# Token-normalisation and convolution chunks rescheduled across the early sort stages and the transposing passes, with the Pool requantise constants rewritten as additions

A Trainium2 kernel in raw Bass, reviewed for correctness before it was run.

## The reference

~~~python
import numpy as np
import jax
import jax.numpy as jnp
def _softmax(x, axis=-1):
    return jax.nn.softmax(x, axis=axis)
def _gelu(x):
    return jax.nn.gelu(x, approximate=True)
def _silu(x):
    return jax.nn.silu(x)
def _sigmoid(x):
    return jax.nn.sigmoid(x)
def _layernorm(x, axis=-1, eps=1e-05):
    m = jnp.mean(x, axis=axis, keepdims=True)
    v = jnp.var(x, axis=axis, keepdims=True)
    return (x - m) / jnp.sqrt(v + eps)
def _scatter_add(tgt, idx, src, axis=0):
    return tgt.at[idx].add(src)
def _segment_sum(src, seg, n):
    return jax.ops.segment_sum(src, seg, n)
kernel_name = 'mk_metaformer_d1_conv_nchw256_r4_a9059a'
def setup_inputs(seed: int=0):
    np.random.seed(seed)
    _w = jnp.asarray
    def _rec_inputs():
        import jax
        import jax.numpy as jnp
        _gk = jax.random.key(seed)
        x = -0.5108 + 73.9 * jax.random.normal(jax.random.fold_in(_gk, 1), (32, 64, 16, 16), jnp.float32)
        return x
    x = _rec_inputs()
    def _L0_conv_setup():
        import jax, jax.numpy as jnp
        import numpy as np
        INT32_MIN = -2147483648.0
        INT32_MAX = 2147483647.0
        def _ste_trunc(x):
            return x + jax.lax.stop_gradient(jnp.trunc(x) - x)
        def _ste_wrap16(x):
            return x + jax.lax.stop_gradient((x + 32768.0) % 65536.0 - 32768.0 - x)
        key = jax.random.key(seed)
        k1, k2, k3, k4, k5 = jax.random.split(key, 5)
        B, C, H, W = (32, 64, 16, 16)
        x = jax.random.randint(k1, (B, C, H, W), -32, 32).astype(jnp.float32)
        weight = jax.random.randint(k2, (C, 1, 3, 3), -127, 32).astype(jnp.float32)
        bias = jax.random.randint(k3, (C,), -8192, 8192).astype(jnp.float32)
        scl_in = jax.random.randint(k4, (C,), 1, 15000).astype(jnp.float32)
        srarh_shift = jax.random.randint(k5, (C,), 0, 16).astype(jnp.float32)
        return {'x': x, 'weight': weight, 'bias': bias, 'scl_in': scl_in, 'srarh_shift': srarh_shift, 'zp': 32, 'upper': 255, 'pad_fill': 0.0}
    _L0_conv_all = _L0_conv_setup()
    _L0_conv_in = {k: v for k, v in _L0_conv_all.items() if k in ('weight', 'bias', 'scl_in', 'srarh_shift', 'pad_fill')}
    del _L0_conv_all
    def _L0_ffn_setup():
        import jax, jax.numpy as jnp
        import numpy as np
        B, N, D = (16, 1024, 64)
        NUM_EXPERTS, TOP_K, HEADS = (4, 2, 4)
        N_EDGES = 262144
        LN_EPS = 1e-05
        def _layernorm(x, g, b):
            mu = x.mean(-1, keepdims=True)
            var = ((x - mu) ** 2).mean(-1, keepdims=True)
            return (x - mu) * jax.lax.rsqrt(var + LN_EPS) * g + b
        def _forward(x, edge_index, W_gat, att_src, att_dst, b_gat, ln_gamma, ln_beta, W1, b1, W2, b2):
            Bc, Nc, Dc = x.shape
            M = Bc * Nc
            x_flat = x.reshape(M, Dc)
            h = (x_flat @ W_gat).reshape(M, HEADS, NUM_EXPERTS)
            loops = jnp.arange(M, dtype=edge_index.dtype)
            src = jnp.concatenate([edge_index[0], loops])
            dst = jnp.concatenate([edge_index[1], loops])
            a_src = (h * att_src).sum(-1)
            a_dst = (h * att_dst).sum(-1)
            e = jax.nn.leaky_relu(a_src[src] + a_dst[dst], negative_slope=0.2)
            e_max = jax.ops.segment_max(e, dst, num_segments=M)
            ee = jnp.exp(e - e_max[dst])
            denom = jax.ops.segment_sum(ee, dst, num_segments=M)
            alpha = ee / (denom[dst] + 1e-16)
            msg = h[src] * alpha[:, :, None]
            agg = jax.ops.segment_sum(msg, dst, num_segments=M).reshape(M, HEADS * NUM_EXPERTS) + b_gat
            scores = _layernorm(agg, ln_gamma, ln_beta).reshape(M, HEADS, NUM_EXPERTS).mean(1)
            scores = scores.reshape(Bc, Nc, NUM_EXPERTS)
            topk_s, topk_i = jax.lax.top_k(scores, TOP_K)
            w = jax.nn.softmax(topk_s, axis=-1)
            out = jnp.zeros_like(x)
            for ei in range(NUM_EXPERTS):
                g = jnp.where(topk_i == ei, w, 0.0).sum(-1)
                hh = jax.nn.gelu(x @ W1[ei] + b1[ei], approximate=False)
                out = out + g[..., None] * (hh @ W2[ei] + b2[ei])
            return out
        key = jax.random.key(seed)
        ks = jax.random.split(key, 8)
        s = 0.05
        return {'x': jax.random.normal(ks[0], (B, N, D), jnp.float32), 'W_gat': jax.random.normal(ks[1], (D, HEADS * NUM_EXPERTS), jnp.float32) * s, 'att_src': jax.random.normal(ks[2], (HEADS, NUM_EXPERTS), jnp.float32) * s, 'att_dst': jax.random.normal(ks[3], (HEADS, NUM_EXPERTS), jnp.float32) * s, 'b_gat': jnp.zeros((HEADS * NUM_EXPERTS,), jnp.float32), 'ln_gamma': jnp.ones((HEADS * NUM_EXPERTS,), jnp.float32), 'ln_beta': jnp.zeros((HEADS * NUM_EXPERTS,), jnp.float32), 'W1': jax.random.normal(ks[4], (NUM_EXPERTS, D, 2 * D), jnp.float32) * s, 'b1': jnp.zeros((NUM_EXPERTS, 2 * D), jnp.float32), 'W2': jax.random.normal(ks[5], (NUM_EXPERTS, 2 * D, D), jnp.float32) * s, 'b2': jnp.zeros((NUM_EXPERTS, D), jnp.float32), 'edge_index': jax.random.randint(ks[6], (2, N_EDGES), 0, B * N, jnp.int32)}
    _L0_ffn_all = _L0_ffn_setup()
    _L0_ffn_in = {k: v for k, v in _L0_ffn_all.items() if k in ('W_gat', 'att_src', 'att_dst', 'b_gat', 'ln_gamma', 'ln_beta', 'W1', 'b1', 'W2', 'b2', 'edge_index')}
    del _L0_ffn_all
    return {'x': x, 'L0_conv_weight': _L0_conv_in['weight'], 'L0_conv_bias': _L0_conv_in['bias'], 'L0_conv_scl_in': _L0_conv_in['scl_in'], 'L0_conv_srarh_shift': _L0_conv_in['srarh_shift'], 'L0_conv_pad_fill': _L0_conv_in['pad_fill'], 'L0_ffn_W_gat': _L0_ffn_in['W_gat'], 'L0_ffn_att_src': _L0_ffn_in['att_src'], 'L0_ffn_att_dst': _L0_ffn_in['att_dst'], 'L0_ffn_b_gat': _L0_ffn_in['b_gat'], 'L0_ffn_ln_gamma': _L0_ffn_in['ln_gamma'], 'L0_ffn_ln_beta': _L0_ffn_in['ln_beta'], 'L0_ffn_W1': _L0_ffn_in['W1'], 'L0_ffn_b1': _L0_ffn_in['b1'], 'L0_ffn_W2': _L0_ffn_in['W2'], 'L0_ffn_b2': _L0_ffn_in['b2'], 'L0_ffn_edge_index': _L0_ffn_in['edge_index']}
def reference(x, L0_conv_weight, L0_conv_bias, L0_conv_scl_in, L0_conv_srarh_shift, L0_conv_pad_fill, L0_ffn_W_gat, L0_ffn_att_src, L0_ffn_att_dst, L0_ffn_b_gat, L0_ffn_ln_gamma, L0_ffn_ln_beta, L0_ffn_W1, L0_ffn_b1, L0_ffn_W2, L0_ffn_b2, L0_ffn_edge_index):
    import jax
    import jax.numpy as jnp
    def _L0_conv_ref(x, weight, bias, scl_in, srarh_shift, zp, upper, pad_fill):
        import jax, jax.numpy as jnp
        import numpy as np
        INT32_MIN = -2147483648.0
        INT32_MAX = 2147483647.0
        def _ste_trunc(x):
            return x + jax.lax.stop_gradient(jnp.trunc(x) - x)
        def _ste_wrap16(x):
            return x + jax.lax.stop_gradient((x + 32768.0) % 65536.0 - 32768.0 - x)
        C = weight.shape[0]
        xp = jnp.pad(x, ((0, 0), (0, 0), (1, 1), (1, 1)), constant_values=pad_fill)
        acc = jax.lax.conv_general_dilated(xp, weight, window_strides=(1, 1), padding='VALID', dimension_numbers=('NCHW', 'OIHW', 'NCHW'), feature_group_count=C)
        acc = acc + bias[None, :, None, None]
        acc = _ste_wrap16(acc)
        prod = acc * scl_in[None, :, None, None]
        shifted = jnp.clip(prod * 2.0, INT32_MIN, INT32_MAX)
        mq = _ste_trunc(shifted / 65536.0)
        sh = srarh_shift[None, :, None, None]
        half = jnp.where(sh > 0, 2.0 ** (sh - 1.0), 0.0)
        rounded = _ste_trunc((mq + half) / 2.0 ** sh)
        return jnp.clip(rounded, 0.0, float(upper)) - zp
    def _L0_ffn_ref(x, W_gat, att_src, att_dst, b_gat, ln_gamma, ln_beta, W1, b1, W2, b2, edge_index):
        import jax, jax.numpy as jnp
        import numpy as np
        B, N, D = (16, 1024, 64)
        NUM_EXPERTS, TOP_K, HEADS = (4, 2, 4)
        N_EDGES = 262144
        LN_EPS = 1e-05
        def _layernorm(x, g, b):
            mu = x.mean(-1, keepdims=True)
            var = ((x - mu) ** 2).mean(-1, keepdims=True)
            return (x - mu) * jax.lax.rsqrt(var + LN_EPS) * g + b
        def _forward(x, edge_index, W_gat, att_src, att_dst, b_gat, ln_gamma, ln_beta, W1, b1, W2, b2):
            Bc, Nc, Dc = x.shape
            M = Bc * Nc
            x_flat = x.reshape(M, Dc)
            h = (x_flat @ W_gat).reshape(M, HEADS, NUM_EXPERTS)
            loops = jnp.arange(M, dtype=edge_index.dtype)
            src = jnp.concatenate([edge_index[0], loops])
            dst = jnp.concatenate([edge_index[1], loops])
            a_src = (h * att_src).sum(-1)
            a_dst = (h * att_dst).sum(-1)
            e = jax.nn.leaky_relu(a_src[src] + a_dst[dst], negative_slope=0.2)
            e_max = jax.ops.segment_max(e, dst, num_segments=M)
            ee = jnp.exp(e - e_max[dst])
            denom = jax.ops.segment_sum(ee, dst, num_segments=M)
            alpha = ee / (denom[dst] + 1e-16)
            msg = h[src] * alpha[:, :, None]
            agg = jax.ops.segment_sum(msg, dst, num_segments=M).reshape(M, HEADS * NUM_EXPERTS) + b_gat
            scores = _layernorm(agg, ln_gamma, ln_beta).reshape(M, HEADS, NUM_EXPERTS).mean(1)
            scores = scores.reshape(Bc, Nc, NUM_EXPERTS)
            topk_s, topk_i = jax.lax.top_k(scores, TOP_K)
            w = jax.nn.softmax(topk_s, axis=-1)
            out = jnp.zeros_like(x)
            for ei in range(NUM_EXPERTS):
                g = jnp.where(topk_i == ei, w, 0.0).sum(-1)
                hh = jax.nn.gelu(x @ W1[ei] + b1[ei], approximate=False)
                out = out + g[..., None] * (hh @ W2[ei] + b2[ei])
            return out
        return _forward(x, edge_index, W_gat, att_src, att_dst, b_gat, ln_gamma, ln_beta, W1, b1, W2, b2)
    def _gn(v, G=32, eps=1e-05):
        B_, C_, H_, W_ = v.shape
        g = v.reshape(B_, G, C_ // G, H_, W_)
        m = jnp.mean(g, axis=(2, 3, 4), keepdims=True)
        s = jnp.var(g, axis=(2, 3, 4), keepdims=True)
        return ((g - m) / jnp.sqrt(s + eps)).reshape(v.shape)
    def _ln_c(v, eps=1e-06):
        m = jnp.mean(v, axis=1, keepdims=True)
        s = jnp.var(v, axis=1, keepdims=True)
        return (v - m) / jnp.sqrt(s + eps)
    def _ln_t(v, eps=1e-05):
        m = jnp.mean(v, axis=-1, keepdims=True)
        s = jnp.var(v, axis=-1, keepdims=True)
        return (v - m) / jnp.sqrt(s + eps)
    def _to_tokens(v):
        B_, C_, H_, W_ = v.shape
        return v.reshape(B_, C_, H_ * W_).transpose(0, 2, 1)
    def _from_tokens(t, like):
        B_, C_, H_, W_ = like.shape
        return t.transpose(0, 2, 1).reshape(B_, C_, H_, W_)
    x = x + _L0_conv_ref(_ln_c(x), L0_conv_weight, L0_conv_bias, L0_conv_scl_in, L0_conv_srarh_shift, 32, 255, L0_conv_pad_fill)
    t = _to_tokens(x)
    t = t + _L0_ffn_ref(_ln_t(t), L0_ffn_W_gat, L0_ffn_att_src, L0_ffn_att_dst, L0_ffn_b_gat, L0_ffn_ln_gamma, L0_ffn_ln_beta, L0_ffn_W1, L0_ffn_b1, L0_ffn_W2, L0_ffn_b2, L0_ffn_edge_index)
    x = _from_tokens(t, x)
    return x
_drawn_inputs = setup_inputs
def setup_inputs(seed=0):
    import zlib
    import numpy as np
    out = dict(_drawn_inputs(seed))
    spreads = {'L0_ffn_b_gat': (0.0, 2.0),
     'L0_ffn_ln_gamma': (1.0, 0.6),
     'L0_ffn_ln_beta': (0.0, 0.8),
     'L0_ffn_b1': (0.0, 2.0),
     'L0_ffn_b2': (0.0, 2.0)}
    factors = {'L0_ffn_W_gat': 8.0,
     'L0_ffn_att_src': 8.0,
     'L0_ffn_att_dst': 8.0,
     'L0_ffn_W1': 8.0,
     'L0_ffn_W2': 8.0}
    for name, (base, spread) in spreads.items():
        noise = np.random.default_rng([zlib.crc32(name.encode()), seed]).standard_normal(out[name].shape)
        drawn = base * np.exp(spread * noise) if base else spread * noise
        out[name] = jnp.asarray(drawn.astype(out[name].dtype))
    for name, factor in factors.items():
        out[name] = (out[name] * factor).astype(out[name].dtype)
    return out
~~~

## The kernel before

This version passed the check below.

Parts that the change does not touch are left out, as marked.

~~~python
import concourse.bass as bass
from concourse import mybir
from contextlib import ExitStack
F32 = mybir.dt.float32
I32 = mybir.dt.int32
ALU = mybir.AluOpType
ACT = mybir.ActivationFunctionType
AX = mybir.AxisListType
P = 128
B, C, S = 32, 64, 256
SIDE = 16
NODES = B * S
EDGES = 262144
COLS = EDGES // P
TILES = NODES // P
HALF = B // 2
TOK = HALF * S
CH = 512
NCH = TOK // CH
PAIRS = TOK // P
HEADS, EXP = 4, 4
HE = HEADS * EXP
HID = 2 * C
SRC_BITS = 13
KEY_ONE = 0x20000000
ROW = HE + HEADS
ST = HEADS + HEADS + HE
TC = 32
PAIRW = 2 * TC
NPAIR = COLS // PAIRW
BLK = 64
NBLK = COLS // BLK
EARLY = 12
NSAMP = NBLK - 1
SROW = NSAMP + 2
GROUP = 8
NGROUP = TILES // GROUP + 1
DROPPED = 9000.0
KEY_END = 2.0 ** -55
BIG = 1.0e30
MAGIC = 12582912.0
FAR = 1 << 20
LN1_EPS, LN2_EPS, LN3_EPS = 1e-6, 1e-5, 1e-5
SLOPE = 0.2
LOG_COLS = 11
LOG_EDGES = 18
def build(nc, A, out):
    ctx = ExitStack()
    with ctx:
        def sb(name, shape, dt=F32):
            return ctx.enter_context(nc.sbuf_tensor(name, shape, dt))
        def sem(name):
            return ctx.enter_context(nc.semaphore(name))
        def dram(name, shape, dt=F32):
            return nc.dram_tensor(name, shape, dt).ap()
        keys_d = dram("keys_d", [P, COLS], I32)
        dests_d = dram("dests_d", [P, COLS])
        rows_d = dram("rows_d", [NODES, ROW])
        adst_d = dram("adst_d", [NODES, HEADS])
        heads_d = dram("heads_d", [EDGES, HEADS])
        state_d = dram("state_d", [EDGES, ST])
        carry_d = dram("carry_d", [NODES, ST])
        x_sb = sb("x_sb", [P, TOK])
        ln2 = sb("ln2", [P, TOK])
        experts = sb("experts", [P, PAIRS, EXP, P])
        ex_flat = experts[:, :, :, :].rearrange("p a e c -> p (a e c)")
        centred = ex_flat[:, 0:TOK]
        square, qb, qc, square2 = (ex_flat[:, 3 * TOK + n * CH:3 * TOK + (n + 1) * CH] for n in range(4))
        qa = [ex_flat[:, TOK + n * CH:TOK + (n + 1) * CH] for n in range(2)]
        SP_ = SIDE + 2
        pad0, padn = 3 * TOK + 5 * CH, 2 * SP_ * SP_
        padded = [ex_flat[:, pad0 + n * padn:pad0 + (n + 1) * padn]
                  .rearrange("p (b r c) -> p b r c", b=2, r=SP_) for n in range(2)]
        LEVELS_T = list(range(LOG_COLS + 1, LOG_EDGES + 1))
        PASSES = 2 * len(LEVELS_T)
        MOVES, at = [], LOG_COLS * (LOG_COLS + 1) // 2 % 2
        for level in LEVELS_T:
            MOVES.append((at, 1 - at, None))
            at = (1 - at + level - LOG_COLS) % 2
            MOVES.append((at, 1 - at, level - LOG_COLS if level < LOG_EDGES else None))
            at = (1 - at + LOG_COLS) % 2
        SORTED = at
        keys = [sb("keys0", [P, COLS]), sb("keys1", [P, COLS])]
        sources = sb("sources", [P, COLS + PAIRW], I32)
        same = sb("same", [P, COLS])
        times = sb("times", [P, COLS])
        work = sb("work", [P, 4096])
        column = work[:, 0:COLS].bitcast(I32)
        nodes1k = work[:, COLS:COLS + GROUP * P].bitcast(I32)
        found = sb("found", [P, TILES + 1, BLK])
        found_flat = found[:, :, :].rearrange("p t b -> p (t b)")
        index = [sb("index0", [P, TC], I32), sb("index1", [P, TC], I32)]
        gathered = [sb("gath0", [P, TC, ROW]), sb("gath1", [P, TC, ROW])]
        state = [sb("state0", [P, TC, ST]), sb("state1", [P, TC, ST])]
# ... lines 95 to 138 left out
        dfirst = sb("dfirst", [P, HEADS])
        hidden = [state[n][:, :, :].rearrange("p t s -> p (t s)")[:, 0:CH] for n in range(2)]
        ident = sb("ident", [P, P])
        blockmean = sb("blockmean", [P, P])
# ... lines 143 to 165 left out
        psum = [ctx.enter_context(nc.psum_tensor(f"ps{n}", [P, 512], F32)) for n in range(8)]
# ... lines 167 to 183 left out
        CHN = HEADS * (1 + EXP)
# ... lines 185 to 202 left out
        def _(sp):
# ... lines 204 to 210 left out
            for h in range(2):
                rows = slice(h * C, (h + 1) * C)
                sp.dma_start(w3[rows, :], A["weight"].rearrange("c a i j -> c (a i j)")).then_inc(s["conv_in"], 16)
                for n, name in enumerate(("bias", "scl_in", "srarh_shift")):
                    sp.dma_start(chan[rows, n:n + 1], A[name].rearrange("(c a) -> c a", a=1)).then_inc(s["chan_in"], 16)
            sp.dma_start(pad_i[:, :], A["pad"].bitcast(I32).rearrange("(a n) -> a n", a=1).broadcast_to([P, 2])) \
              .then_inc(s["pad_in"], 16)
# ... lines 218 to 271 left out
            sp.dma_start(carried, carry_d.rearrange("(t p) s -> p t s", p=P)).then_inc(s["carry_in"], 16)
            for c in range(NCH):
                sp.wait_ge(s["final"], c + 1)
                for h in range(2):
                    sp.dma_start(out[h * HALF + 2 * c:h * HALF + 2 * c + 2].rearrange("b c i j -> c b (i j)"),
                                 x_sb[h * C:(h + 1) * C, c * CH:(c + 1) * CH].rearrange("p (b s) -> p b s", b=2)) \
                      .then_inc(s["out_done"], 16)
            sp.wait_ge(s["out_done"], 16 * 2 * NCH)
        @block.gpsimd
        def _(pool):
# ... lines 282 to 302 left out
            settle(pool.memset(blockmean[0:C, 0:C], 1.0 / C))
            settle(pool.memset(blockmean[C:P, C:P], 1.0 / C))
            settle(pool.memset(shift2[0:1, P - 1:P], 1.0))
            settle(pool.affine_select(out=ident[:, :], in_=ident[:, :], compare_op=ALU.not_equal, fill=1.0, base=0,
                                      pattern=[[-1, P]], channel_multiplier=1))
            settle(pool.affine_select(out=shift1[:, :], in_=shift1[:, :], compare_op=ALU.not_equal, fill=1.0, base=-1,
                                      pattern=[[-1, P]], channel_multiplier=1))
            pool.tensor_tensor(centring[:, :], ident[:, :], blockmean[:, :], ALU.subtract).then_inc(s["made"], 1)
            pool.wait_ge(s["conv_in"], 32)
            pool.wait_ge(s["made"], 1)
            for k in range(9):
                pool.tensor_scalar(taps[:, k, :], ident[:, :], w3[:, k:k + 1], None, ALU.mult).then_inc(s["taps_made"], 1)
                pool.wait_ge(s["taps_made"], k + 1)
            settle(pool.memset(neutral, 0.0))
            pool.memset(neutral.rearrange("p (t s) -> p t s", s=ST)[:, :, 0:HEADS], -BIG).then_inc(s["neutral_ready"], 1)
            pool.wait_ge(s["neutral_ready"], 1)
            half_b, inv_b = half_s[:, 0:1], pow_i[:, 1:2].bitcast(F32)
            def round_down(value):
                settle(pool.tensor_scalar(qb, value, MAGIC, MAGIC, ALU.add, ALU.subtract))
                settle(pool.tensor_tensor(qc, value, qb, ALU.subtract))
                settle(pool.tensor_scalar(qc, qc, 0.0, None, ALU.is_lt))
                settle(pool.tensor_tensor(qb, qb, qc, ALU.subtract))
            def requantise(c):
                cs = slice(c * CH, (c + 1) * CH)
                a = qa[c % 2]
                pool.wait_ge(s["acc_out"], c + 1)
                settle(pool.tensor_scalar(a, a, 32768.0, 2.0 ** -16, ALU.add, ALU.mult))
                round_down(a)
                settle(pool.tensor_tensor(a, a, qb, ALU.subtract))
                settle(pool.tensor_scalar(a, a, 65536.0, 32768.0, ALU.mult, ALU.subtract))
                settle(pool.tensor_scalar(a, a, chan[:, 1:2], 2.0 ** -15, ALU.mult, ALU.mult))
                settle(pool.tensor_scalar(a, a, 32768.0, 0.0, ALU.min, ALU.max))
                round_down(a)
                settle(pool.tensor_scalar(a, qb, half_b, inv_b, ALU.add, ALU.mult))
                round_down(a)
                settle(pool.tensor_scalar(qb, qb, 255.0, 32.0, ALU.min, ALU.subtract))
                pool.tensor_tensor(x_sb[:, cs], x_sb[:, cs], qb, ALU.add).then_inc(s["x1_ready"], 1)
                pool.wait_ge(s["x1_ready"], c + 1)
            pool.wait_ge(s["shifts_ready"], 1)
            for c in range(NCH):
                requantise(c)
            node_bound, edge_bound, block_bound = (pool.to_reg(n - 1) for n in (NODES, EDGES, P * NBLK))
            def gather_rows(u):
                for t in range(TC):
                    pool.indirect_dma_start(out=gathered[u][:, t, :], out_offset=None, in_=rows_d,
                                            in_offset=bass.IndirectOffsetOnAxis(ap=index[u][:, t:t + 1], axis=0),
                                            bounds_check=node_bound, oob_is_err=False).then_inc(s[f"gath{u}"], 16)
            key_blocks = keys_d.rearrange("p (a b) -> (p a) b", b=BLK)
            pool.wait_ge(s["keysort_out"], 16)
            pool.wait_ge(s["blocks_ready"], 1)
            for j in range(NBLK + 1):
                dst = keys[1 - SORTED][:, j * BLK:(j + 1) * BLK].bitcast(I32) if j < NBLK else prev[:, :]
                pool.indirect_dma_start(out=dst, out_offset=None, in_=key_blocks,
                                        in_offset=bass.IndirectOffsetOnAxis(ap=blocks_i[:, j:j + 1], axis=0),
# ... lines 357 to 399 left out
        def _(pe):
            T = nc.tensor
# ... lines 402 to 410 left out
            pe.wait_ge(s["x_in"], 32)
            with pe.Fori(0, NCH) as i:
                pe.wait_ge(s["ln1_squared"], i)
                T.matmul(ps_centre[:, :], centring[:, :], x_sb[:, bass.ds(i * CH, CH)], start=True, stop=True) \
                    .then_inc(s["ln1_centred"], 1)
                pe.wait_ge(s["ln1_squared"], i + 1)
                pe.wait_ge(s["ln1_std"], i)
                for j in range(CH // P):
                    last = T.matmul(ps_var[:, 2 * j:2 * j + 2], square[:, j * P:(j + 1) * P], halves[:, :],
                                    start=True, stop=True)
# ... lines 421 to 423 left out
            wg = wgat[:, :, :].rearrange("p a n -> p (a n)")
            def conv(c):
                pe.wait_ge(s["padded_ready"], c + 1)
                if c >= 1:
                    pe.wait_ge(s["acc_out"], c)
                for k in range(9):
                    last = T.matmul(ps_conv[:, :], taps[:, k, :],
                                    padded[c % 2][:, :, k // 3:k // 3 + SIDE, k % 3:k % 3 + SIDE],
                                    start=(k == 0), stop=(k == 8))
                last.then_inc(s["conv_done"], 1)
            def spread(bank, scales):
                for j in range(CH // P):
                    for h in range(2):
                        last = T.matmul(bank[h * C:(h + 1) * C, j * P:(j + 1) * P], scales(j, h).broadcast_to([P, C]),
                                        ident[:, :], start=True, stop=True)
                last.then_inc(s["spread_ready"], 1)
            def spread1(c):
                pe.wait_ge(s["ln1_scale"], 1)
                if c >= 1:
                    pe.wait_ge(s["padded_ready"], c)
                spread(ps_var, lambda j, h: std1[:, 1, c * 8 + 2 * j + h:c * 8 + 2 * j + h + 1])
            def norm2(c):
                pe.wait_ge(s["x1_ready"], c + 1)
                if c == 0:
                    pe.wait_ge(s["ln1_std"], NCH)
                T.matmul(ps_centre[:, :], centring[:, :], x_sb[:, c * CH:(c + 1) * CH], start=True, stop=True) \
                    .then_inc(s["ln2_centred"], 1)
                pe.wait_ge(s["ln2_squared"], c + 1)
                if c >= 1:
                    pe.wait_ge(s["h_used"], c)
                for j in range(CH // P):
                    o = j * (2 * HE + 2)
                    T.matmul(ps_h[:, o:o + 2 * HE], ln2[:, c * CH + j * P:c * CH + (j + 1) * P], wg,
                             start=True, stop=True)
                    last = T.matmul(ps_h[:, o + 2 * HE:o + 2 * HE + 2], square2[:, j * P:(j + 1) * P], halves[:, :],
                                    start=True, stop=True)
                last.then_inc(s["h_done"], 1)
            spread1(0)
            for n in range(PASSES):
                pe.wait_ge(s["keys_out"], n + 1)
                src = keys[MOVES[n][0]]
                for b in range(4):
                    for j in range(4):
                        cs = (b * 4 + j) * P
                        last = T.transpose(tr_ps[b][:, j * P:(j + 1) * P], src[:, cs:cs + P], ident[:, :])
                    last.then_inc(s["keys_moved"], 1)
                if n < NCH:
                    conv(n)
                if n + 1 < NCH:
                    spread1(n + 1)
                if 2 <= n < NCH + 2:
                    norm2(n - 2)
                if n >= PASSES - 2:
                    pe.wait_ge(s["table_ready"], 1)
                    for c in range((n - PASSES + 2) * 4, (n - PASSES + 3) * 4):
                        if c >= 4:
                            pe.wait_ge(s["ln2_ready"], c - 3)
                        spread(psum[4 + c % 4], lambda j, h: vtok[:, 0, h * PAIRS + 4 * c + j:h * PAIRS + 4 * c + j + 1])
            pe.wait_ge(s["counted"], 1)
            T.matmul(ps_conv[:, 0:1], ones[:, :], share[:, 0:1], start=True, stop=True).then_inc(s["total"], 1)
            pe.wait_ge(s["banks_moved"], 4 * PASSES)
            pe.wait_ge(s["ln2_ready"], NCH)
            pe.wait_ge(s["w1_in"], 32)
            pe.wait_ge(s["w2_in"], 16)
            pe.wait_ge(s["b2_in"], 16)
            def experts_group(g):
                c, h = g // 2, g % 2
                if g >= 1:
                    pe.wait_ge(s["ex_ready"], 2 * g)
                for bank in range(2):
                    T.matmul(psum[2 + bank][:, :].rearrange("p (a n) -> p a n", a=2), onesrow[:, :],
                             b2[:, :].rearrange("p (a n) -> p a n", a=1).broadcast_to([1, 2, EXP * C]),
                             start=True, stop=False, skip_group_check=True)
                for e in range(EXP):
                    k = g * EXP + e
                    if k >= 2:
                        pe.wait_ge(s["hid_ready"], k - 1)
                    T.matmul(psum[k % 2][:, :], w1[:, h, e, :], ln2[:, c * CH:(c + 1) * CH], start=True, stop=True) \
                        .then_inc(s["hid_ps"], 1)
                    if e >= 1:
# ... lines 504 to 507 left out
            pe.wait_ge(s["width"], 1)
            T.matmul(ps_conv[0:1, 128:256], srow[:, SROW - 1:SROW], ident[:, :], start=True, stop=True) \
                .then_inc(s["width_max"], 1)
            pe.wait_ge(s["border_ready"], 1)
            T.matmul(ps_conv[:, 0:3], shift1[:, :], border[:, 0:3], start=True, stop=True).then_inc(s["border_moved"], 1)
            for c in range(NGROUP):
                tiles = GROUP if c < NGROUP - 1 else 1
# ... lines 515 to 522 left out
                last.then_inc(s["sampled"], 1)
            for g in range(EARLY, 2 * NCH):
                experts_group(g)
            pe.wait_ge(s["first_ready"], 1)
# ... lines 527 to 530 left out
            for n in range(4):
                last = T.transpose(ps_centre[0:CHN, n * P:(n + 1) * P], cx[:, n, :], ident[:, :])
            last.then_inc(s["carry_t"], 1)
            pe.wait_ge(s["carry_c"], 1)
            for n in range(2):
                last = T.transpose(ps_var[:, n * 32:n * 32 + CHN], ct[:, 10 + n, :], ident[0:CHN, 0:CHN])
            last.then_inc(s["carry_b"], 1)
            for c in range(NCH):
                pe.wait_ge(s["gated"], c + 1)
                if c >= 2:
                    pe.wait_ge(s["final"], c - 1)
                for j in range(CH // P):
                    for e in range(EXP):
                        last = T.matmul(psum[c % 2][:, j * P:(j + 1) * P], experts[:, c * 4 + j, e, :], ident[:, :],
                                        start=(e == 0), stop=(e == EXP - 1))
                last.then_inc(s["out_ps"], 1)
        @block.scalar
        def _(act):
            N = nc.scalar
            act.wait_ge(s["signs_ready"], 1)
            with act.Fori(0, NCH) as i:
                act.wait_ge(s["ln1_centred"], i + 1)
                N.activation(centred[:, bass.ds(i * CH, CH)], ps_centre[:, :], ACT.Copy)
                N.activation(square, ps_centre[:, :], ACT.Square).then_inc(s["ln1_squared"], 1)
                act.wait_ge(s["ln1_var"], i + 1)
                N.activation(std1[:, 0, bass.ds(i * 8, 8)], ps_var[:, 0:8], ACT.Sqrt, bias=eps[:, 0:1]) \
                 .then_inc(s["ln1_std"], 1)
            for n in range(PASSES):
                dst = keys[MOVES[n][1]]
                for b in range(4):
                    act.wait_ge(s["keys_moved"], 4 * n + b + 1)
                    sign = 1.0 if MOVES[n][2] is None else signs[:, MOVES[n][2]:MOVES[n][2] + 1]
                    N.activation(dst[:, b * 512:(b + 1) * 512], tr_ps[b][:, :], ACT.Copy, scale=sign) \
                     .then_inc(s["banks_moved"], 1)
                if n < NCH:
                    act.wait_ge(s["conv_done"], n + 1)
                    if n == 0:
                        act.wait_ge(s["chan_in"], 16 * 6)
                    if n >= 2:
                        act.wait_ge(s["x1_ready"], n - 1)
                    N.activation(qa[n % 2], ps_conv[:, :], ACT.Identity, bias=chan[:, 0:1]).then_inc(s["acc_out"], 1)
                if 2 <= n < NCH + 2:
                    c = n - 2
                    act.wait_ge(s["ln2_centred"], c + 1)
                    N.activation(ln2[:, c * CH:(c + 1) * CH], ps_centre[:, :], ACT.Copy)
                    N.activation(square2, ps_centre[:, :], ACT.Square).then_inc(s["ln2_squared"], 1)
                if n == NCH + 2:
                    act.wait_ge(s["vtok_ready"], 1)
                    N.activation(vtok[:, 1, :], vtok[:, 0, :], ACT.Sqrt, bias=eps[:, 1:2]).then_inc(s["vtok_std"], 1)
            act.wait_ge(s["b1_in"], 16)
            act.wait_ge(s["table_ready"], 1)
            act.wait_ge(s["ln2_ready"], NCH)
            for g in range(2 * NCH):
                c, h = g // 2, g % 2
                for e in range(EXP):
                    k = g * EXP + e
                    act.wait_ge(s["hid_ps"], k + 1)
                    if k >= 2:
                        act.wait_ge(s["ex_ps"], k - 1)
                    N.activation(hidden[k % 2], psum[k % 2][:, :], ACT.Gelu, bias=b1[:, e:e + 1]) \
                     .then_inc(s["hid_ready"], 1)
                act.wait_ge(s["ex_ps"], (g + 1) * EXP)
                for bank in range(2):
                    pair = 4 * c + 2 * bank
                    N.activation(experts[:, pair:pair + 2, :, h * C:(h + 1) * C],
                                 psum[2 + bank][:, :].rearrange("p (a e n) -> p a e n", a=2, e=EXP), ACT.Copy) \
                     .then_inc(s["ex_ready"], 1)
            act.wait_ge(s["pairs_ready"], 1)
            pairs = act.value_load(pairs_i[0:1, 0:1], min_val=1, max_val=NPAIR)
            with act.Fori(0, NPAIR) as i:
                with act.If(i < pairs):
                    for u in range(2):
                        act.wait_ge(s["diffs_ready"], i * 2 + (u + 1))
                        N.activation(weight, diff, ACT.Exp).then_inc(s["weights_ready"], 1)
                with act.Else():
                    pass
            act.wait_ge(s["carry_diff"], 1)
            N.activation(ct[:, 6:8, :], ct[:, 4:6, :], ACT.Exp).then_inc(s["carry_w"], 1)
            act.wait_ge(s["node_diff"], 1)
            N.activation(tri2, tri, ACT.Exp).then_inc(s["node_w"], 1)
            act.wait_ge(s["node_var"], 1)
            N.activation(nsm[1], nsm[0], ACT.Sqrt, bias=eps[:, 2:3], scale=1.0 / HE).then_inc(s["node_std"], 1)
            act.wait_ge(s["top_ready"], 1)
            N.activation(nt[5], nt[4], ACT.Exp).then_inc(s["top_exp"], 1)
        @block.vector
        def _(dve):
            V = nc.vector
# ... lines 618 to 633 left out
            src_i, dst_i = keys[0][:, :].bitcast(I32), keys[1][:, :].bitcast(I32)
            V.tensor_scalar(src_i, src_i, float(NODES - 1), 0.0, ALU.min, ALU.max)
            link(V.tensor_scalar(dst_i, dst_i, float(NODES), 0.0, ALU.min, ALU.max))
            link(V.tensor_scalar(dst_i, dst_i, SRC_BITS, KEY_ONE, ALU.logical_shift_left, ALU.bitwise_or))
            link(V.tensor_tensor(src_i, src_i, dst_i, ALU.bitwise_or))
# ... lines 639 to 656 left out
            for n in range(2):
                link(V.memset(padded[n], 0.0))
                link(V.tensor_scalar(padded[n], padded[n], pad_f[:, 0:1], None, ALU.add))
            dve.wait_ge(s["chan_in"], 16 * 6)
            sh = chan[:, 2:3]
            V.tensor_scalar(half_s[:, 2:3], sh, 0.0, None, ALU.is_gt)
# ... lines 663 to 665 left out
            def stage(src, dst, k, j, signal=None):
                def end(ins):
                    link(ins) if signal is None else ins.then_inc(s[signal], 1)
                if k is None:
                    a = src[:, :].rearrange("p (n t j) -> p n t j", t=2, j=j)
                    b = dst[:, :].rearrange("p (n t j) -> p n t j", t=2, j=j)
                    V.tensor_tensor(b[:, :, 0, :], a[:, :, 0, :], a[:, :, 1, :], ALU.min)
                    end(V.tensor_tensor(b[:, :, 1, :], a[:, :, 0, :], a[:, :, 1, :], ALU.max))
                    return
                a = src[:, :].rearrange("p (g d n t j) -> p g d n t j", d=2, n=k // (2 * j), t=2, j=j)
                b = dst[:, :].rearrange("p (g d n t j) -> p g d n t j", d=2, n=k // (2 * j), t=2, j=j)
                for d in range(2):
                    low, high = (ALU.min, ALU.max) if d == 0 else (ALU.max, ALU.min)
                    V.tensor_tensor(b[:, :, d, :, 0, :], a[:, :, d, :, 0, :], a[:, :, d, :, 1, :], low)
                    ins = V.tensor_tensor(b[:, :, d, :, 1, :], a[:, :, d, :, 0, :], a[:, :, d, :, 1, :], high)
                end(ins)
            def norm1(c):
                cs = slice(c * CH, (c + 1) * CH)
                if c == 0:
                    dve.wait_ge(s["ln1_std"], NCH)
                    V.reciprocal(std1[:, 1, :], std1[:, 0, :]).then_inc(s["ln1_scale"], 1)
                dve.wait_ge(s["spread_ready"], c + 1)
                if c >= 2:
                    dve.wait_ge(s["conv_done"], c - 1)
                V.tensor_tensor(padded[c % 2][:, :, 1:1 + SIDE, 1:1 + SIDE],
                                centred[:, cs].rearrange("p (b r c) -> p b r c", b=2, r=SIDE),
                                ps_var[:, :].rearrange("p (b r c) -> p b r c", b=2, r=SIDE), ALU.mult) \
                 .then_inc(s["padded_ready"], 1)
                dve.wait_ge(s["padded_ready"], c + 1)
            def round_down(dst, scratch, value, scalar, op):
                link(V.tensor_scalar(scratch, value, scalar, MAGIC, op, ALU.add))
                link(V.tensor_scalar(scratch, scratch, MAGIC, None, ALU.subtract))
                link(V.scalar_tensor_tensor(out=dst, in0=value, scalar=scalar, in1=scratch, op0=op, op1=ALU.is_lt))
                link(V.tensor_tensor(dst, scratch, dst, ALU.subtract))
            def norm2(c):
                cs = slice(c * CH, (c + 1) * CH)
                dve.wait_ge(s["spread_ready"], NCH + c + 1)
                V.tensor_tensor(ln2[:, cs], ln2[:, cs], psum[4 + c % 4][:, :], ALU.mult).then_inc(s["ln2_ready"], 1)
                dve.wait_ge(s["ln2_ready"], c + 1)
            def keep_rows(c):
                dve.wait_ge(s["h_done"], c + 1)
                hp = ps_h[:, 0:CH // P * (2 * HE + 2)].rearrange("p (j n) -> p j n", n=2 * HE + 2)
                for h in range(2):
                    t0 = h * PAIRS + 4 * c
                    V.tensor_copy(table[:, t0:t0 + 4, 0:HE], hp[:, :, h * HE:(h + 1) * HE])
                    ins = V.tensor_copy(vtok[:, 0, t0:t0 + 4], hp[:, :, 2 * HE + h])
                ins.then_inc(s["h_used"], 1)
            def attention_terms():
                dve.wait_ge(s["rows_in"], 16 * 5)
                dve.wait_ge(s["vtok_std"], 1)
                link(V.reciprocal(vtok[:, 0, :], vtok[:, 1, :]))
                link(V.tensor_tensor(table[:, :, 0:HE], table[:, :, 0:HE],
                                     vtok[:, 0, :].rearrange("p (t a) -> p t a", a=1).broadcast_to([P, TILES, HE]), ALU.mult))
                prod = [ex_flat[:, n * TILES * HE:(n + 1) * TILES * HE] for n in range(2)]
                for n in range(2):
                    ins = V.tensor_tensor(prod[n].rearrange("p (t n) -> p t n", n=HE), table[:, :, 0:HE],
                                          rowc[:, n:n + 1, :].broadcast_to([P, TILES, HE]), ALU.mult)
                link(ins)
                V.tensor_reduce(table[:, :, HE:ROW], prod[0].rearrange("p (t h e) -> p t h e", h=HEADS, e=EXP),
                                AX.X, ALU.add)
                V.tensor_reduce(adst[:, :, :], prod[1].rearrange("p (t h e) -> p t h e", h=HEADS, e=EXP),
                                AX.X, ALU.add).then_inc(s["table_ready"], 1)
            def move(n):
                if n < NCH:
                    norm1(n)
                if 3 <= n < NCH + 3:
                    keep_rows(n - 3)
                if n == NCH + 2:
                    dve.wait_ge(s["h_used"], NCH)
                    V.tensor_copy(vtok[:, 1, :], vtok[:, 0, :]).then_inc(s["vtok_ready"], 1)
                if n == NCH + 3:
                    attention_terms()
                if n >= PASSES - 2:
                    for c in range((n - PASSES + 2) * 4, (n - PASSES + 3) * 4):
                        norm2(c)
                dve.wait_ge(s["banks_moved"], 4 * (n + 1))
            at, n = 0, 0
            for level in range(1, LOG_COLS + 1):
                for bit in range(level - 1, -1, -1):
                    k = None if level == LOG_COLS else 1 << level
                    stage(keys[at], keys[1 - at], k, 1 << bit)
                    at = 1 - at
            for level in LEVELS_T:
                V.tensor_scalar(keys[at][:, :], keys[at][:, :], signs[:, level - 1 - LOG_COLS:level - LOG_COLS], None,
                                ALU.mult).then_inc(s["keys_out"], 1)
                assert MOVES[n][0] == at and MOVES[n][1] == 1 - at
                move(n)
                n, at = n + 1, 1 - at
                for bit in range(level - LOG_COLS - 1, -1, -1):
                    k = None if level == LOG_EDGES else 1 << (level - LOG_COLS)
                    stage(keys[at], keys[1 - at], k, 1 << bit, None if bit else "keys_out")
                    at = 1 - at
                assert MOVES[n][0] == at and MOVES[n][1] == 1 - at
                move(n)
                n, at = n + 1, 1 - at
                for bit in range(LOG_COLS - 1, -1, -1):
                    last = level == LOG_EDGES and bit == 0
                    stage(keys[at], keys[1 - at], None, 1 << bit, "sorted_ready" if last else None)
                    at = 1 - at
            assert at == SORTED
            dve.wait_ge(s["sorted_ready"], 1)
            sk = keys[at][:, :].bitcast(I32)
            other = keys[1 - at][:, :].bitcast(I32)
            link(V.tensor_scalar(keys[1 - at][:, :], keys[at][:, :], KEY_END, None, ALU.is_lt, ALU.add,
                                 accum_out=share[:, 1:2]))
            V.tensor_copy(share[:, 0:1], share[:, 1:2]).then_inc(s["counted"], 1)
            V.tensor_copy(share_f[:, :], share_i[:, :])
            V.tensor_copy(share[:, 2:3], signs_i[:, 7:8])
            dve.wait_ge(s["total"], 1)
            link(V.tensor_scalar(share[:, 3:4], ps_conv[:, 0:1], float(P * BLK - 1), 1.0 / (P * BLK), ALU.add, ALU.mult))
            round_down(share[:, 4:5], share[:, 5:6], share[:, 3:4], 1.0, ALU.mult)
            link(V.tensor_scalar(share[:, 4:5], share[:, 4:5], 1.0, None, ALU.max))
            V.tensor_scalar(share[:, 7:8], share[:, 4:5], float(BLK), None, ALU.mult)
            link(V.tensor_tensor(share[:, 6:7], share[:, 4:5], share[:, 2:3], ALU.mult))
            V.tensor_scalar(blocks_i[:, 0:NBLK], share_f[:, 0:NBLK], share[:, 6:7], float(P * NBLK - 1), ALU.add, ALU.min)
            V.tensor_scalar(blocks_i[:, NBLK:NBLK + 1], share[:, 6:7], -1.0, 0.0, ALU.add, ALU.max) \
             .then_inc(s["blocks_ready"], 1)
            dve.wait_ge(s["shared_in"], 16 * (NBLK + 1))
            dve.wait_ge(s["blocks_ready"], 1)
            own = keys[1 - at]
            own_i = own[:, :].bitcast(I32)
            kept = sources[:, 0:COLS].bitcast(F32)
            real = same
            far = [keys[at][:, :].bitcast(I32), found_flat[:, 0:COLS].bitcast(I32)]
            moves = found_flat[:, COLS:2 * COLS].bitcast(I32)
            dve.wait_ge(s["neutral_out"], 16)
# ... lines 792 to 800 left out
            V.tensor_copy(srow[:, SROW - 1:SROW], times[:, COLS - 1:COLS]).then_inc(s["width"], 1)
            link(V.scalar_tensor_tensor(out=real[:, :], in0=column, scalar=1.0, in1=times[:, :], op0=ALU.add, op1=ALU.subtract))
            link(V.tensor_tensor(far[0], real[:, :], kept, ALU.mult))
            f = 0
            for b in range(LOG_COLS):
                k = 1 << b
                link(V.tensor_scalar(moves, far[f], k, None, ALU.bitwise_and))
# ... lines 808 to 811 left out
            dve.wait_ge(s["width_max"], 1)
            link(V.tensor_reduce(pairs_f[:, 0:1], ps_conv[0:1, 128:256], AX.X, ALU.max))
            link(V.tensor_scalar(pairs_f[:, 0:1], pairs_f[:, 0:1], float(PAIRW - 1), 1.0 / PAIRW, ALU.add, ALU.mult))
            link(V.tensor_scalar(pairs_f[:, 0:1], pairs_f[:, 0:1], (1.0 / PAIRW - 1.0) / 2.0, MAGIC, ALU.add, ALU.add))
# ... lines 816 to 830 left out
            dve.wait_ge(s["dests_ready"], 1)
            V.tensor_scalar(dfirst_i[:, :], dests[:, 0:1], float(NODES - 1), None, ALU.min).then_inc(s["idx_ready"], 1)
            V.tensor_scalar(srow[:, 0:NSAMP], dests.rearrange("p (a b) -> p a b", b=BLK)[:, 1:NBLK, 0], 0.0, None, ALU.add)
            V.tensor_scalar(srow[:, NSAMP:NSAMP + 1], share[:, 2:3], float(COLS), None, ALU.mult)
# ... lines 835 to 878 left out
            for c in range(NGROUP):
# ... lines 880 to 883 left out
                V.scalar_tensor_tensor(out=onehot[c % 2][:, 0:n], in0=nodes1k[:, 0:n], scalar=group_f[:, 0, c:c + 1],
                                       in1=above[:, 0:n], op0=ALU.is_gt, op1=ALU.subtract).then_inc(s["onehot"], 1)
                dve.wait_ge(s["onehot"], c + 1)
                if c >= 1:
# ... lines 888 to 910 left out
            V.tensor_copy(scat_i[:, :, :], scat_f[:, :, :]).then_inc(s["places_ready"], 1)
            dve.wait_ge(s["ex_ready"], 4 * NCH)
            dve.wait_ge(s["dfirst_in"], 16)
            V.tensor_copy(adst_e[1][:, :, TC - 1], dfirst[:, :])
# ... lines 915 to 917 left out
            STEPS = 8
            pairs = dve.value_load(pairs_i[0:1, 0:1], min_val=1, max_val=NPAIR)
            def edge_chunk(i, u):
# ... lines 921 to 952 left out
                after(V.tensor_tensor(diff[:, 1], top[:, :, 0:TC], top[:, :, 1:TC + 1], ALU.subtract))
                V.tensor_scalar(diff[:, 1], diff[:, 1], 0.0, None, ALU.min).then_inc(s["diffs_ready"], 1)
                dve.wait_ge(s["weights_ready"], i * 2 + (u + 1))
                V.tensor_tensor(diff[:, 0], weight[:, 1], by_head(sm), ALU.mult)
# ... lines 957 to 989 left out
            M_, V_, D_, C_ = (ct[:, n, :] for n in range(4))
# ... lines 991 to 998 left out
            link(V.tensor_tensor(ct[:, 5, 1:P], ct[:, 9, 0:P - 1], ct[:, 9, 1:P], ALU.subtract))
            V.tensor_scalar(ct[:, 5, :], ct[:, 5, :], 0.0, None, ALU.min).then_inc(s["carry_diff"], 1)
            dve.wait_ge(s["carry_w"], 1)
            V.tensor_tensor(ct[:, 7, :], ct[:, 7, :], C_, ALU.mult)
# ... lines 1003 to 1073 left out
            def per_four(x):
                return x.rearrange("p (t a) -> p t a", a=1).broadcast_to([P, TILES, EXP])
            V.tensor_tensor(nt[4], nt[3], per_four(nsm[5]), ALU.subtract).then_inc(s["top_ready"], 1)
            dve.wait_ge(s["top_exp"], 1)
            link(V.tensor_tensor(nt[5], nt[5], nt[6], ALU.mult))
# ... lines 1079 to 1096 left out
def kernel(**inputs):
# ... lines 1098 to 1102 left out
    for name, value in inputs.items():
# ... lines 1104 to 1111 left out
        args[short] = nc.dram_tensor("in_" + short, a.shape, mybir.dt.from_np(a.dtype), kind="ExternalInput").ap()
    out = nc.dram_tensor("out", (B, C, SIDE, SIDE), F32, kind="ExternalOutput").ap()
# ... lines 1114 to 1116 left out
~~~

## The change

The eight chunks of first layer norm, depthwise convolution, requantisation and second layer norm used to run one per transposing pass of the edge sort. The new schedule starts the first five chunks during the in-partition sort stages, at stages 14, 25, 36, 47 and 58 of 66. The other three are spread over pairs of passes. The row table and the attention terms then finish at passes 8 and 9, and the scaling of `ln2` is spread over the last four passes at two chunks each. On Pool, subtractions of constants become additions of negated constants with the same results.

~~~diff
--- before.py
+++ after.py
@@ -29,8 +29,10 @@
 PAIRW = 2 * TC
 NPAIR = COLS // PAIRW
 BLK = 64
 NBLK = COLS // BLK
+EARLY_CHUNKS = 5
+CHUNK_STAGES = 11
 EARLY = 12
 NSAMP = NBLK - 1
 SROW = NSAMP + 2
 GROUP = 8
@@ -72,8 +74,10 @@
         padded = [ex_flat[:, pad0 + n * padn:pad0 + (n + 1) * padn]
                   .rearrange("p (b r c) -> p b r c", b=2, r=SP_) for n in range(2)]
         LEVELS_T = list(range(LOG_COLS + 1, LOG_EDGES + 1))
         PASSES = 2 * len(LEVELS_T)
+        SCALE_SLOT = PASSES - NCH // 2
+        ROWS_SLOT = SCALE_SLOT - 2
         MOVES, at = [], LOG_COLS * (LOG_COLS + 1) // 2 % 2
         for level in LEVELS_T:
             MOVES.append((at, 1 - at, None))
             at = (1 - at + level - LOG_COLS) % 2
@@ -317,9 +321,9 @@
             pool.memset(neutral.rearrange("p (t s) -> p t s", s=ST)[:, :, 0:HEADS], -BIG).then_inc(s["neutral_ready"], 1)
             pool.wait_ge(s["neutral_ready"], 1)
             half_b, inv_b = half_s[:, 0:1], pow_i[:, 1:2].bitcast(F32)
             def round_down(value):
-                settle(pool.tensor_scalar(qb, value, MAGIC, MAGIC, ALU.add, ALU.subtract))
+                settle(pool.tensor_scalar(qb, value, MAGIC, -MAGIC, ALU.add, ALU.add))
                 settle(pool.tensor_tensor(qc, value, qb, ALU.subtract))
                 settle(pool.tensor_scalar(qc, qc, 0.0, None, ALU.is_lt))
                 settle(pool.tensor_tensor(qb, qb, qc, ALU.subtract))
             def requantise(c):
@@ -328,15 +332,15 @@
                 pool.wait_ge(s["acc_out"], c + 1)
                 settle(pool.tensor_scalar(a, a, 32768.0, 2.0 ** -16, ALU.add, ALU.mult))
                 round_down(a)
                 settle(pool.tensor_tensor(a, a, qb, ALU.subtract))
-                settle(pool.tensor_scalar(a, a, 65536.0, 32768.0, ALU.mult, ALU.subtract))
+                settle(pool.tensor_scalar(a, a, 65536.0, -32768.0, ALU.mult, ALU.add))
                 settle(pool.tensor_scalar(a, a, chan[:, 1:2], 2.0 ** -15, ALU.mult, ALU.mult))
                 settle(pool.tensor_scalar(a, a, 32768.0, 0.0, ALU.min, ALU.max))
                 round_down(a)
                 settle(pool.tensor_scalar(a, qb, half_b, inv_b, ALU.add, ALU.mult))
                 round_down(a)
-                settle(pool.tensor_scalar(qb, qb, 255.0, 32.0, ALU.min, ALU.subtract))
+                settle(pool.tensor_scalar(qb, qb, 255.0, -32.0, ALU.min, ALU.add))
                 pool.tensor_tensor(x_sb[:, cs], x_sb[:, cs], qb, ALU.add).then_inc(s["x1_ready"], 1)
                 pool.wait_ge(s["x1_ready"], c + 1)
             pool.wait_ge(s["shifts_ready"], 1)
             for c in range(NCH):
@@ -457,26 +461,31 @@
                              start=True, stop=True)
                     last = T.matmul(ps_h[:, o + 2 * HE:o + 2 * HE + 2], square2[:, j * P:(j + 1) * P], halves[:, :],
                                     start=True, stop=True)
                 last.then_inc(s["h_done"], 1)
-            spread1(0)
+            for c in range(EARLY_CHUNKS):
+                spread1(c)
+                conv(c)
+                if c >= 1:
+                    norm2(c - 1)
             for n in range(PASSES):
                 pe.wait_ge(s["keys_out"], n + 1)
                 src = keys[MOVES[n][0]]
                 for b in range(4):
                     for j in range(4):
                         cs = (b * 4 + j) * P
                         last = T.transpose(tr_ps[b][:, j * P:(j + 1) * P], src[:, cs:cs + P], ident[:, :])
                     last.then_inc(s["keys_moved"], 1)
-                if n < NCH:
-                    conv(n)
-                if n + 1 < NCH:
-                    spread1(n + 1)
-                if 2 <= n < NCH + 2:
-                    norm2(n - 2)
-                if n >= PASSES - 2:
+                c = EARLY_CHUNKS + n // 2
+                if n % 2 == 0 and c < NCH:
+                    spread1(c)
+                if n % 2 == 1 and c < NCH:
+                    conv(c)
+                if n % 2 == 1 and c <= NCH:
+                    norm2(c - 1)
+                if n >= SCALE_SLOT:
                     pe.wait_ge(s["table_ready"], 1)
-                    for c in range((n - PASSES + 2) * 4, (n - PASSES + 3) * 4):
+                    for c in range((n - SCALE_SLOT) * 2, (n - SCALE_SLOT) * 2 + 2):
                         if c >= 4:
                             pe.wait_ge(s["ln2_ready"], c - 3)
                         spread(psum[4 + c % 4], lambda j, h: vtok[:, 0, h * PAIRS + 4 * c + j:h * PAIRS + 4 * c + j + 1])
             pe.wait_ge(s["counted"], 1)
@@ -554,28 +563,36 @@
                 N.activation(square, ps_centre[:, :], ACT.Square).then_inc(s["ln1_squared"], 1)
                 act.wait_ge(s["ln1_var"], i + 1)
                 N.activation(std1[:, 0, bass.ds(i * 8, 8)], ps_var[:, 0:8], ACT.Sqrt, bias=eps[:, 0:1]) \
                  .then_inc(s["ln1_std"], 1)
+            def conv_out(c):
+                act.wait_ge(s["conv_done"], c + 1)
+                if c == 0:
+                    act.wait_ge(s["chan_in"], 16 * 6)
+                if c >= 2:
+                    act.wait_ge(s["x1_ready"], c - 1)
+                N.activation(qa[c % 2], ps_conv[:, :], ACT.Identity, bias=chan[:, 0:1]).then_inc(s["acc_out"], 1)
+            def centre2(c):
+                act.wait_ge(s["ln2_centred"], c + 1)
+                N.activation(ln2[:, c * CH:(c + 1) * CH], ps_centre[:, :], ACT.Copy)
+                N.activation(square2, ps_centre[:, :], ACT.Square).then_inc(s["ln2_squared"], 1)
+            for c in range(EARLY_CHUNKS):
+                conv_out(c)
+                if c >= 1:
+                    centre2(c - 1)
             for n in range(PASSES):
                 dst = keys[MOVES[n][1]]
                 for b in range(4):
                     act.wait_ge(s["keys_moved"], 4 * n + b + 1)
                     sign = 1.0 if MOVES[n][2] is None else signs[:, MOVES[n][2]:MOVES[n][2] + 1]
                     N.activation(dst[:, b * 512:(b + 1) * 512], tr_ps[b][:, :], ACT.Copy, scale=sign) \
                      .then_inc(s["banks_moved"], 1)
-                if n < NCH:
-                    act.wait_ge(s["conv_done"], n + 1)
-                    if n == 0:
-                        act.wait_ge(s["chan_in"], 16 * 6)
-                    if n >= 2:
-                        act.wait_ge(s["x1_ready"], n - 1)
-                    N.activation(qa[n % 2], ps_conv[:, :], ACT.Identity, bias=chan[:, 0:1]).then_inc(s["acc_out"], 1)
-                if 2 <= n < NCH + 2:
-                    c = n - 2
-                    act.wait_ge(s["ln2_centred"], c + 1)
-                    N.activation(ln2[:, c * CH:(c + 1) * CH], ps_centre[:, :], ACT.Copy)
-                    N.activation(square2, ps_centre[:, :], ACT.Square).then_inc(s["ln2_squared"], 1)
-                if n == NCH + 2:
+                c = EARLY_CHUNKS + n // 2
+                if n % 2 == 1 and c < NCH:
+                    conv_out(c)
+                if n % 2 == 1 and c <= NCH:
+                    centre2(c - 1)
+                if n == ROWS_SLOT:
                     act.wait_ge(s["vtok_ready"], 1)
                     N.activation(vtok[:, 1, :], vtok[:, 0, :], ACT.Sqrt, bias=eps[:, 1:2]).then_inc(s["vtok_std"], 1)
             act.wait_ge(s["b1_in"], 16)
             act.wait_ge(s["table_ready"], 1)
@@ -725,27 +742,36 @@
                                 AX.X, ALU.add)
                 V.tensor_reduce(adst[:, :, :], prod[1].rearrange("p (t h e) -> p t h e", h=HEADS, e=EXP),
                                 AX.X, ALU.add).then_inc(s["table_ready"], 1)
             def move(n):
-                if n < NCH:
-                    norm1(n)
-                if 3 <= n < NCH + 3:
-                    keep_rows(n - 3)
-                if n == NCH + 2:
+                c = EARLY_CHUNKS + n // 2
+                if n % 2 == 1 and c < NCH:
+                    norm1(c)
+                if n % 2 == 0 and n < ROWS_SLOT and EARLY_CHUNKS - 2 + n // 2 < NCH - 1:
+                    keep_rows(EARLY_CHUNKS - 2 + n // 2)
+                if n == ROWS_SLOT:
+                    keep_rows(NCH - 1)
                     dve.wait_ge(s["h_used"], NCH)
                     V.tensor_copy(vtok[:, 1, :], vtok[:, 0, :]).then_inc(s["vtok_ready"], 1)
-                if n == NCH + 3:
+                if n == ROWS_SLOT + 1:
                     attention_terms()
-                if n >= PASSES - 2:
-                    for c in range((n - PASSES + 2) * 4, (n - PASSES + 3) * 4):
+                if n >= SCALE_SLOT:
+                    for c in range((n - SCALE_SLOT) * 2, (n - SCALE_SLOT) * 2 + 2):
                         norm2(c)
                 dve.wait_ge(s["banks_moved"], 4 * (n + 1))
-            at, n = 0, 0
+            at, n, stages = 0, 0, 0
+            token_stages = [LOG_COLS * (LOG_COLS + 1) // 2 - 8 - CHUNK_STAGES * c for c in reversed(range(EARLY_CHUNKS))]
             for level in range(1, LOG_COLS + 1):
                 for bit in range(level - 1, -1, -1):
                     k = None if level == LOG_COLS else 1 << level
                     stage(keys[at], keys[1 - at], k, 1 << bit)
                     at = 1 - at
+                    stages += 1
+                    if stages in token_stages:
+                        c = token_stages.index(stages)
+                        norm1(c)
+                        if c >= 2:
+                            keep_rows(c - 2)
             for level in LEVELS_T:
                 V.tensor_scalar(keys[at][:, :], keys[at][:, :], signs[:, level - 1 - LOG_COLS:level - LOG_COLS], None,
                                 ALU.mult).then_inc(s["keys_out"], 1)
                 assert MOVES[n][0] == at and MOVES[n][1] == 1 - at
~~~

## The check

The check is the build for the chip, then a run in the instruction-level simulator with its race detector on. The run must end, and the outputs must be finite and agree with the reference within bounds. The ways it can end:

A. it passes
B. a data race: two accesses to the same memory (SBUF, PSUM or DRAM) that nothing orders, a PSUM bank conflict among them
C. a semaphore race: a wait that different increments can meet, or an increment or clear that is not ordered with a wait and can change what the wait sees
D. deadlock or hang: instructions wait on each other for ever, whether the build finds the cycle, the simulator stops, or the run times out
E. NaN or inf turns up in an output or on the way
F. wrong values: finite, but they differ from the reference by more than the check allows
G. a read of memory that was never written or still holds another tile's data, or an access out of bounds
H. the build refuses the kernel: no space, an operand or instruction that the hardware rules do not allow, or a check of the builder such as low-precision accumulation
I. the chip stops the program with an error

## The review, before the run

Constants: NCH = 8, PASSES = 14, SCALE_SLOT = 10, ROWS_SLOT = 8, and `token_stages` = [14, 25, 36, 47, 58]. All five fall inside the 66 stages, and `index` returns 0 to 4 in ascending order.

**Coverage of chunks.**
- PE `spread1` and `conv` run 0–4 early. `spread1` then runs 5, 6, 7 at n = 0, 2, 4, and `conv` at n = 1, 3, 5.
- PE `norm2` runs 0–3 early, then 4–7 at n = 1, 3, 5, 7.
- ACT `conv_out` and `centre2` follow the same slots in the same order.
- DVE `norm1` runs 0–4 early, then 5–7 at n = 1, 3, 5.
- `keep_rows` runs 0–2 early, 3–6 at n = 0, 2, 4, 6, and 7 at n = 8.
- Each chunk is handled once and in order, so every cumulative count stays aligned. `spread_ready` reaches 8 before the scaling spreads, as `NCH + c + 1` assumes.

**Deadlock, the riskiest area.**
- For c from 2 to 4, DVE `norm1(c)` needs `spread1(c)`, which PE issues after `norm2(c-2)`.
- When c-2 ≥ 1, that needs `h_used` ≥ c-2, which comes from `keep_rows(c-3)` at the previous stage slot.
- `keep_rows(c-2)` follows `norm1(c)` and needs `h_done` c-1, already issued before `spread1(c)`.
- Early `norm2(3)` needs `h_used` 3, given by `keep_rows(2)` at stage 58, before the first `keys_out`.
- At n = 1, `norm1(5)` has its spread from n = 0. ACT copies the banks before waiting for `conv_done` 6.
- At n = 7, `norm2(7)` needs `h_used` 7, from `keep_rows(6)` at n = 6.
- At n = 8, DVE signals `vtok_ready` before it waits for `banks_moved`. ACT answers with `vtok_std` before n = 9.
- Pool needs only `shifts_ready` and `acc_out`. No cycle appears.

**Buffers used again.**
- `padded[c % 2]`: `conv_done` ≥ c-1 covers `conv(c-2)`.
- `qa[c % 2]`: `x1_ready` ≥ c-1 covers `requantise(c-2)`.
- `ps_conv` is guarded by `acc_out`, `ps_var` by `padded_ready`, `ps_h` by `h_used`, and `ps_centre` by `ln2_squared`.
- `square2`: `ln2_centred` comes from a matmul issued after the previous chunk's readers. TensorE matmuls complete in program order, as the Trainium skill's TensorE page says. The old order rested on the same edge.
- `centred` is overwritten by `prod` at n = 9, after the last `norm1` at n = 5.

**PSUM in the scaling slots.**
- Banks 4–7 are free by n = 10. `table_ready` follows `keep_rows(7)`, and PE itself has waited for `x1_ready` 8, `ln2_squared` 8 and `padded_ready` 8.
- Chunks 4–7 wait for `ln2_ready` 1–4, which frees the bank of chunk c-4.
- DVE reads two chunks per pass, matching what PE writes.

**Lost ordering.** The early work no longer passes through `keys_out`. `ln1_scale` and `padded_ready` 1 still carry the whole DVE setup to PE, because between setup and the old slot DVE ran only `stage` calls and one multiplication by `signs` on `keys`. `chan_in` is still awaited for c == 0.

**DVE program order.** The token work starts after the preceding stage's `link`. It touches neither `keys` buffer nor `at`.

**Numerics.** Adding `-MAGIC`, `-32768.0` or `-32.0` equals subtracting the positive constant in fp32. Chunk arithmetic is otherwise unchanged.

**Uninitialised reads and build.** `padded` is cleared in the DVE setup before the sort stages. Shapes and slices are unchanged. The new names are defined before use, and the inner `c` variables are local.

**Least trust.** The omitted PE lines before `def conv` must hold the waits for `taps` and `wgat`. The old kernel needed them too, and no shown wait of the old path from setup to `conv(0)` could have replaced them. The omitted declarations of `table` and `vtok` are the other unseen part. Their order against DVE setup and Pool is unchanged.

Chances: A 92%, B 3%, C 1%, D 2%, E 0.3%, F 0.7%, G 0.5%, H 0.4%, I 0.1%.

Forecast: A

## The result

The version passed the check.

## Which parts matter

Each of these was run through the same check:

- the change without its part at lines 558 to 577 (from `for n in range(PASSES):`) of the kernel before: deadlocked ("DeadlockException: Deadlock detected! / simulate(): machine quiescent with 56 timeline(s) still parked — deadlock: /   core 0 I-1072: parked on DeviceAcquire { device: Engine { engine: PE, component: WAIT_STAGE }, role: OTHER, parts: DeviceParts { mask: 65535, mode: 0 } }")

## Why

The check passed, so no order, race or value fault showed in simulation. The one run with a part left out shows where the schedule is tight.

**PE against ACT in the early loop.** That run kept the old ACT loop at lines 558 to 577 and deadlocked.
- In PE order, the early loop runs `conv(0)` and then `conv(1)`, and both precede pass 0 and its transposes. `conv(1)` waits for `acc_out` 1.
- In the old ACT order, pass 0 first waits `act.wait_ge(s["keys_moved"], 4 * n + b + 1)`, which is 1. Only after the four banks does it reach the `acc_out` increment.
- PE at `conv(1)` is therefore the holder of the transposes, and ACT at `keys_moved` 1 is the holder of `acc_out` 1. Each waits for the other.
- DVE then stops in `norm1(2)`, which needs the spread that PE issues after `conv(1)`. Pool waits for `acc_out` 1.
- The message names an instruction parked on PE's `WAIT_STAGE` but no semaphore, so this chain is read from the code.

The passing version breaks the cycle with `for c in range(EARLY_CHUNKS):` on ACT, where `conv_out(c)` stands before any `keys_moved` wait.

**PE against DVE in the early loop.** `norm2(c)` waits for `h_used` c when c is at least 1.
- DVE supplies it with `keep_rows(c - 1)`, which the early slots run right after `norm1(c + 1)`.
- PE `norm2(1)` stands before `spread1(3)`, and DVE `norm1(3)` needs that spread. `keep_rows(0)` follows `norm1(2)`, so `h_used` 1 arrives in time.
- Had the early slot run `keep_rows(c - 3)` under `if c >= 3:`, `keep_rows(0)` would follow `norm1(3)`, and PE and DVE would wait for each other (not run).

**Handover to the passes.** Early rows end at `keep_rows(2)`.
- `move(0)` runs `keep_rows(3)`, whose `h_done` 4 comes from early `norm2(3)`. It gives the `h_used` 4 that `norm2(4)` needs at n = 1.
- `norm1(5)` at n = 1 has its spread from n = 0. The other pairs follow alike, and `keep_rows(7)` falls at n = 8.

**The tail of the passes.**
- At n = 8 DVE posts `vtok_ready` before it waits for that pass's banks, and ACT moves those banks before it waits for `vtok_ready`. `attention_terms` at n = 9 then finds `vtok_std`.
- PE waits for `table_ready` at n = 10, after it.
- Scaling spreads for chunks 4 to 7 wait `pe.wait_ge(s["ln2_ready"], c - 3)`, so no bank is rewritten before DVE has used it.

**Buffers.** `qa` is protected by `x1_ready`, `padded` by `conv_done`, and `ps_var` by `padded_ready`. These waits go by chunk number, not pass number, so they moved with the chunks. `prod` covers columns 0 to 2047 of `ex_flat`, inside `centred`, and is written at n = 9 after the last `norm1` at n = 5.

**Numbers.** Adding a negated constant gives the same fp32 result as subtracting it, and the arithmetic of each chunk is otherwise the same.

**Not settled.** No run leaves out the Pool constants, the PE part or the DVE part alone. The omitted lines hold some waits and bank aliases, on which only the pass itself speaks.

## On a chip

The pass says nothing of speed: Pool's requantisation of the first chunks can now overlap the early DVE sort stages, which read two SBUF inputs, and the Trainium skill's SBUF page says such DVE instructions contend with Pool instructions that read SBUF, the later one blocking fully. PSUM collisions depend on real overlap; the code's per-bank waits are meant to exclude them, but no chip run is shown.

## The review in hindsight

The forecast was right. The deciding step was the deadlock walk: "When c-2 ≥ 1, that needs `h_used` ≥ c-2, which comes from `keep_rows(c-3)` at the previous stage slot." It put the PE and DVE queues side by side and found the early `spread_ready`, `h_used` and `h_done` waits between them supplied by earlier instructions.

One gap is real but did no harm. The edge that the left-out run shows to be fatal, PE `conv(1)` waiting for `acc_out` 1 from ACT, appears only as a buffer guard ("`ps_conv` is guarded by `acc_out`") and as the note that ACT follows "the same slots in the same order". The early deadlock walk itself did not go through ACT. Checking that `conv_out(0)` precedes the first `keys_moved` wait would have closed that edge explicitly.

## What to carry to other kernels

When work moves ahead of a loop on one engine, each engine that feeds its waits must reach those increments without waiting for anything that loop produces. Here, leaving only the ACT share in the old loop deadlocked the kernel. Write each in-order queue as a list and, for every wait, check that the increment stands before anything in the supplier's queue that needs the waiter to go on. A wait that guards a buffer, such as `acc_out`, is also an edge in that walk.
